# A change to a kernel

A Trainium2 kernel in Tile. Each change is traced through the code before it is run; then its result is given, and at the end why.

## The inputs

From the reference program:

~~~python
kernel_name = 'mk_xattn_ffn_d1_seqx_r4_fa3e8d'
~~~

The reference program's inputs, by name, type and shape:

~~~text
x: float32 [8, 256, 512]
fside_S2_0: float32 [256]
ctx_2048: float32 [8, 256, 512]
L0_xattn_k: float32 [32, 512]
L0_ffn_gate_w: float32 [8, 512]
L0_ffn_shared_wg: float32 [704, 512]
L0_ffn_shared_wu: float32 [704, 512]
L0_ffn_shared_wd: float32 [512, 704]
L0_ffn_exp_wg: float32 [8, 352, 512]
L0_ffn_exp_wu: float32 [8, 352, 512]
L0_ffn_exp_wd: float32 [8, 512, 352]
~~~

## The kernel

This version passes the check below.

~~~python
from contextlib import ExitStack
import concourse.bass as bass
import concourse.tile as tile
from concourse import mybir
from concourse.masks import make_identity
from concourse._compat import with_exitstack
F32 = mybir.dt.float32
I32 = mybir.dt.int32
AF = mybir.ActivationFunctionType
ALU = mybir.AluOpType
AX = mybir.AxisListType
PE = mybir.EngineType.PE
P = 128
B, D, L = 8, 256, 512
NH = 8
H = D // NH
NT = 16
R = D // NT
NTOK = NT * P
NLB = L // P
NCHUNK = 4
TPC = NT // NCHUNK
TC = TPC * P
NEXP = 8
FF = 352
F_TILES = [(0, 128), (128, 128), (256, 96)]
SFF = 2 * FF
NSF = 6
LAST = SFF % P
NGU = 2 * NLB * FF
NWD = len(F_TILES) * L
Q = 32
NQ = P // Q
HALVES = 2 * NTOK // P
CPE = NTOK // P
SQUARES = (7, 8, 9, 11, 12, 13, 14)
NPURE, NMIX, NCOND = 26, NEXP, 16
NSURE, NHALF = NPURE + NMIX, NMIX + NCOND
NBLK = NPURE + NHALF
HP = P // 2
SIN, SOUT = (0, 0, 1, 1), (0, 1, 1, 0)
BIN, BOUT = (1, 3, 0, 2), (0, 2, 1, 3)
STRAIGHT, TURNED = (6, 7, 4, 5, 3, 2, 5, 4), (2, 3)
TZ = [(d, d - 1) for d in STRAIGHT] + [(d - 1, d) for d in TURNED] + [(1, 0), (0, 1)]
NTZ = len(TZ) * HP
TZ_AT = {(0, 3): 0, (1, 3): 2, (0, 1): 4, (1, 2): 4, (0, 2): 6, (2, 3): 8}
TZ_10, TZ_01 = 10, 11
H9 = 10
EPS = 1e-5
CTXBUFS, TZBUFS = 5, 3
WARM, FILL = 5, 3
SCALE = 2.5
@with_exitstack
def tile_xattn_moe(
    ctx: ExitStack,
    tc: tile.TileContext,
    x: bass.AP,
    xv: bass.AP,
    cT: bass.AP,
    toep: bass.AP,
    skip: bass.AP,
    gwT: bass.AP,
    sgu: bass.AP,
    sd: bass.AP,
    egu: bass.AP,
    ed: bass.AP,
    out: bass.AP,
):
    nc = tc.nc
    V, G, A, T, S = nc.vector, nc.gpsimd, nc.scalar, nc.tensor, nc.sync
    ctx.enter_context(tc.manual_schedule())
    PS = bass.MemoryType.PSUM
    def pool(name, bufs=1, stack=ctx, **kw):
        return stack.enter_context(tc.tile_pool(name=name, bufs=bufs, **kw))
    shared_scope, conv_scope, ps_scope = ExitStack(), ExitStack(), ExitStack()
    const = pool("const")
    small = pool("small", 2)
    dram = pool("dram", space=bass.MemoryType.DRAM)
    rows = pool("rows", 4)
    shp = pool("shp", stack=shared_scope)
    cvp = pool("cvp", 3, stack=conv_scope, side="right")
    ps_acc = pool("ps_acc", 3, stack=ps_scope, space=PS)
    ps_tp = pool("ps_tp", 2, stack=ps_scope, space=PS)
    x1, x2, ctxT, tzs = {}, {}, {}, {}
    def load_tile(t):
        if t < NT:
            x1[t] = cvp.tile([P, L], F32, tag="x1", name=f"x1_{t}")
            S.dma_start(out=x1[t], in_=xv[t])
            ctxT[t] = cvp.tile([P, NLB + 2, B, R], F32, tag="ctx", name=f"ctxT_{t}", bufs=CTXBUFS)
            S.dma_start(out=ctxT[t], in_=cT[t])
    def load_residual(t):
        if 0 <= t < NT:
            x2[t] = shp.tile([P, L], F32, tag="x2", name=f"x2_{t}", bufs=9)
            S.dma_start(out=x2[t], in_=x[t])
    def load_toeplitz(h):
        if h < H:
            tzs[h] = cvp.tile([P, NTZ], F32, tag="tz", name=f"tz_{h}", bufs=TZBUFS)
            S.dma_start(out=tzs[h], in_=toep[h])
    load_tile(0)
    load_toeplitz(0)
    load_tile(1)
    load_toeplitz(1)
    ones = const.tile([P, P], F32, name="ones")
    G.memset(ones, 1.0)
    A.activation(const.tile([P, 1], F32, name="table_first"), ones[:, :1], AF.Sqrt)
    filler = rows.tile([P, 2 * P], F32, tag="xg", name="filler")
    G.memset(filler, 0.0)
    ident = const.tile([P, P], F32, name="ident")
    make_identity(nc, ident)
    skip_sb = const.tile([P, D], F32, name="skip_sb")
    S.dma_start(out=skip_sb, in_=skip.partition_broadcast(P))
    gw_sb = const.tile([P, NLB, 32], F32, name="gw_sb")
    G.memset(gw_sb, 0.0)
    S.dma_start(out=gw_sb[:, :, :NEXP], in_=gwT.rearrange("(k p) e -> p k e", p=P))
    load_tile(2)
    rank = const.tile([P, NEXP], F32, name="rank")
    base = const.tile([P, NEXP], F32, name="base")
    for e in range(NEXP):
        G.memset(rank[:, e : e + 1], float(NEXP - e))
        G.memset(base[:, e : e + 1], float(NTOK * e))
    upper = const.tile([P, P], F32, name="upper")
    G.memset(upper, 1.0)
    G.affine_select(
        out=upper,
        in_=upper,
        pattern=[[1, P]],
        compare_op=ALU.is_gt,
        fill=0.0,
        base=0,
        channel_multiplier=-1,
    )
    def iota(name, n, step, mult, base=0, dtype=F32):
        t = const.tile([P, n], dtype, name=name)
        G.iota(
            t,
            pattern=[[step, n]],
            base=base,
            channel_multiplier=mult,
            allow_small_or_imprecise_dtypes=True,
        )
        return t
    tokoff = iota("tokoff", NT, P, 1, base=-NTOK)
    lane = iota("lane", 1, 0, 1)
    place = const.tile([P, NEXP], F32, name="place")
    G.tensor_copy(place, base)
    xn_d = dram.tile([NTOK + P, L], F32, name="xn_d")
    xv_d = [dram.tile([P, L], F32, name=f"xv_d{t}") for t in range(NT)]
    cv_d = {t: dram.tile([P, L], F32, name=f"cv_d{t}") for t in SQUARES}
    NCOL = NEXP * CPE
    table = dram.tile([P * NCOL, 2], F32, name="table")
    zero = rows.tile([P, L], F32, tag="xg", name="zero")
    G.memset(zero, 0.0)
    S.dma_start(out=table.rearrange("(p c) f -> p (c f)", p=P), in_=zero[:, : 2 * NCOL])
    S.dma_start(out=xn_d[NTOK:, :], in_=zero)
    S.dma_start(out=out[NTOK:, :], in_=zero)
    entries = const.tile([P, NCHUNK, TPC, 2, 2], F32, name="entries")
    masks = []
    for n in range(2):
        G.tensor_copy(
            entries[:, :, :, n, 0], tokoff.rearrange("p (c i) -> p c i", c=NCHUNK)
        )
        masks.append(const.tile([P, 2 * TPC + 1, NEXP], F32, name=f"mask{n}"))
        G.memset(masks[n], 0.0)
    wsh = shp.tile([P, NLB, 2 * SFF], F32, name="wsh")
    wshd = shp.tile([P, NSF, L], F32, name="wshd")
    def load_shared():
        S.dma_start(out=wsh, in_=sgu)
        S.dma_start(
            out=wshd[:, : NSF - 1], in_=sd[: (NSF - 1) * P].rearrange("(t p) d -> p t d", p=P)
        )
        for half in range(2):
            S.dma_start(
                out=wshd[half * LAST : (half + 1) * LAST, NSF - 1], in_=sd[(NSF - 1) * P :]
            )
    def stats(mv, n, src):
        st = small.tile([P, V.BN_STATS_DIM], F32, tag="st", name=f"st{n}")
        V.bn_stats(st, src)
        V.bn_aggr(mv, st)
    eps = const.tile([P, 1], F32, name="eps")
    G.memset(eps, EPS)
    def root(n, var, scale):
        r = small.tile([P, 1], F32, tag="rstd", name=f"rstd{n}", bufs=3)
        A.activation(r, var, AF.Sqrt, scale=scale, bias=eps)
        return r
    def sums_of(src, scratch, n):
        mean = small.tile([P, 1], F32, tag="mean", name=f"mean{n}")
        var = small.tile([P, 1], F32, tag="var", name=f"var{n}")
        A.activation(scratch, src, AF.Identity, accum_out=mean)
        A.mul(mean, mean, -1.0 / L)
        A.activation(scratch, src, AF.Square, bias=mean, accum_out=var)
        return mean, var
    def bias_of(n, mean, r):
        nb = small.tile([P, 1], F32, tag="nb", name=f"nb{n}", bufs=3)
        A.mul(nb, mean, r)
        return r, nb
    def rstd_of(mv, n):
        r = root(n, mv[:, 1:2], 1.0)
        V.reciprocal(r, r)
        nb = small.tile([P, 1], F32, tag="nb", name=f"nb{n}", bufs=3)
        V.scalar_tensor_tensor(nb, mv[:, 0:1], -1.0, r, ALU.mult, ALU.mult)
        return r, nb
    def normed(xn, src, rb):
        A.activation(xn, src, AF.Identity, scale=rb[0], bias=rb[1])
    def transposed(dst, src, n):
        pt = ps_tp.tile([P, NLB, P], F32, tag="tp", name=f"pt{n}")
        for k in range(NLB):
            T.transpose(pt[:, k, :], src[:, k * P : (k + 1) * P], ident)
        A.copy(dst, pt)
    vT, convT, xfT, xn1, xn2 = {}, {}, {}, {}, {}
    def make_first_vT():
        vT[0] = cvp.tile([P, NLB, B, R], F32, tag="vT", name="vT_0")
        xn = xn1.pop(0)
        pt = ps_tp.tile([P, NLB, P], F32, tag="tp", name="ptv_0")
        for mb in range(NLB):
            k = BIN.index(mb)
            T.transpose(pt[:, k, :], xn[:, k * P : (k + 1) * P], ident)
        first = BIN.index(0)
        for at in slice(first, first + 1), slice(0, first), slice(first + 1, NLB):
            A.copy(vT[0][:, at].rearrange("p k b r -> p k (b r)"), pt[:, at])
    def make_vT(t):
        vT[t] = cvp.tile([P, NLB, B, R], F32, tag="vT", name=f"vT_{t}")
        transposed(vT[t].rearrange("p k b r -> p k (b r)"), xn1.pop(t), f"v_{t}")
    xq = {}
    def quarters(key, rows_d):
        xq[key] = cvp.tile([P, NQ, P], F32, tag="xq", name=f"xq_{key[0]}{key[1]}", bufs=3)
        for q in range(NQ):
            S.dma_start(
                out=xq[key][q * Q : (q + 1) * Q],
                in_=rows_d[:, q * P : (q + 1) * P].rearrange("(c b) m -> b c m", b=Q),
            )
    def squares_T(dst, key):
        V.transpose(
            dst.rearrange("p k (c b) -> p c k b", b=Q),
            xq.pop(key).rearrange("p c (k a) -> p c k a", a=Q),
        )
    ahead = {}
    def first_sums(t):
        if t >= NT:
            return
        xn1[t] = cvp.tile([P, NQ, NLB, Q], F32, tag="xn1", name=f"xn1_{t}", bufs=2)
        ahead[t] = sums_of(x1[t], xn1[t].rearrange("p s k a -> p (s k a)"), f"1_{t}")
    def first_root(t):
        mean, var = ahead[t]
        ahead[t] = mean, root(f"1_{t}", var, 1.0 / L)
    def first_norm(t):
        mean, r = ahead.pop(t)
        V.reciprocal(r, r)
        rb = bias_of(f"1_{t}", mean, r)
        xn = xn1.pop(t)
        normed(xn, x1.pop(t).rearrange("p (k s a) -> p s k a", s=NQ, a=Q), rb)
        A.dma_start(out=xv_d[t], in_=xn.rearrange("p s k a -> p (s k a)"))
    def square_vT(t):
        vT[t] = cvp.tile([P, NLB, B, R], F32, tag="vT", name=f"vT_{t}")
        squares_T(vT[t].rearrange("p k b r -> p k (b r)"), ("v", t))
    def second_norm(t, rb):
        xn = cvp.tile([P, L], F32, tag="xn2", name=f"xn2_{t}", bufs=2)
        normed(xn, x2[t], rb)
        A.dma_start(out=xn_d[t * P : (t + 1) * P, :], in_=xn)
        if t < NT - 1:
            return
        xn2[t] = cvp.tile([P, NLB, NQ, Q], F32, tag="xn1", name="xn2_kqa", bufs=2)
        A.copy(xn2[t], xn.rearrange("p (q k a) -> p k q a", q=NQ, a=Q))
    def xfT_of(t):
        c, i = divmod(t, TPC)
        if i == 0:
            xfT[c] = shp.tile([P, NLB, TPC, P], F32, tag="xfT", name=f"xfT_{c}", bufs=2)
        return xfT[c][:, :, i, :]
    def square_xfT(t):
        squares_T(xfT_of(t), ("f", t))
    def make_xfT(t):
        transposed(xfT_of(t), xn2.pop(t).rearrange("p k q a -> p (k q a)"), f"f_{t}")
    kvs, kss, boths = {}, {}, {}
    def head_cols(h):
        t, hh = divmod(h, 2)
        return t, slice(hh * NH, (hh + 1) * NH)
    def make_kv(h):
        if h >= H:
            return
        t, cols = head_cols(h)
        kv = cvp.tile([P, NLB, B, NH, NH], F32, tag="kv", name=f"kv_{h}")
        for mb in range(NLB):
            at = BIN.index(mb)
            G.tensor_tensor(
                kv[:, mb],
                vT[t][:, at, :, cols].unsqueeze(2).to_broadcast([P, B, NH, NH]),
                ctxT[t][:, at, :, cols].unsqueeze(3).to_broadcast([P, B, NH, NH]),
                ALU.mult,
            )
        kvs[h] = kv
        if h >= H9:
            ks = rows.tile([P, L], F32, tag="xg", name=f"ks_{h}")
            flat = kv.rearrange("p k b j i -> p k (b j i)")
            G.tensor_tensor(ks, flat[:, 0], flat[:, 1], ALU.add)
            td = cvp.tile([P, 2, P], F32, tag="td", name=f"td_{h}", bufs=2)
            tb = tzs[h][:, : 4 * P].rearrange("p (n m q) -> p n m q", n=2, m=2)
            G.tensor_tensor(td, tb[:, :, 0], tb[:, :, 1], ALU.subtract)
            kss[h] = ks, td
    def conv_products(h):
        kv, tz = kvs.pop(h).rearrange("p k b j i -> p k (b j i)"), tzs.pop(h)
        nine = h >= H9
        if nine:
            ks, td = kss.pop(h)
            same = ps_acc.tile([P, 2, L], F32, tag="acc", name=f"same_{h}")[:, 0]
        pss = {
            n: ps_acc.tile([P, 2, B, NH, NH], F32, tag="acc", name=f"cv_{h}_{n}")
            for n in ((1, 0) if nine else (0, 1))
        }
        places = [BOUT.index(lb) for lb in range(NLB)]
        banks = [pss[n // 2][:, n % 2].rearrange("p b j i -> p (b j i)") for n in places]
        half = slice(0, HP), slice(HP, P)
        whole = slice(0, P)
        total = [1, 2, 2, 3] if nine else [1, 2, 3, 4]
        left = [[n] * 2 for n in total]
        def product(lb, w, x, cols=whole):
            here = [n for n in range(2) if cols.start <= n * HP < cols.stop]
            first = left[lb][here[0]] == total[lb]
            for n in here:
                left[lb][n] -= 1
            T.matmul(
                banks[lb][cols],
                lhsT=w,
                rhs=x,
                start=first,
                stop=left[lb][here[0]] == 0,
            )
        def of(at, n=2, rows=whole):
            return tz[rows, at * HP : (at + n) * HP]
        def diagonal():
            for lb in range(NLB):
                product(lb, of(TZ_01 if SIN[lb] else TZ_10, 1), kv[:, lb], half[1 - SOUT[lb]])
            for lb in range(NLB):
                rows = half[SIN[lb]]
                at = TZ_10 if SIN[lb] else TZ_01
                product(lb, of(at, 1, rows), kv[rows, lb], half[SOUT[lb]])
        if h == 0:
            order = [(0, 1), (0, 2), (0, 3), (1, 2), (1, 3), None, (2, 3)]
        elif not nine:
            order = [None, (0, 2), (1, 2), (0, 1), (0, 3), (1, 3), (2, 3)]
        else:
            order = [(0, 1), (2, 3)]
            T.matmul(same, lhsT=of(TZ_AT[0, 2]), rhs=ks, start=True, stop=True)
            again, turned = [
                rows.tile([P, L], F32, tag="xg", name=f"{name}_{h}") for name in ("same", "turned")
            ]
            for n in range(2):
                A.copy(turned[half[n]], same[half[1 - n]])
            A.copy(again, same)
            boths[h] = {2: again, 3: turned}
        for pair in order:
            if pair is None:
                diagonal()
            else:
                mb, lb = pair
                product(lb, of(TZ_AT[pair]), kv[:, mb])
        if nine:
            product(3, td[:, 0], kv[:, 0])
            diagonal()
            product(2, td[:, 1], kv[:, 1])
        return pss
    def weigh(h, n, ps):
        t, cols = head_cols(h)
        if t not in convT:
            convT[t] = cvp.tile([P, NLB, B, R], F32, tag="conv", name=f"convT_{t}")
        for i, lb in enumerate(BOUT[2 * n : 2 * n + 2]):
            if lb in boths.get(h, ()):
                bank = ps[:, i].rearrange("p b j i -> p (b j i)")
                V.tensor_tensor(bank, bank, boths[h].pop(lb), ALU.add)
        prod = cvp.tile([P, 2 * B, NH, NH], F32, tag="prod", name=f"prod_{h}_{n}", bufs=1)
        two = slice(2 * n, 2 * n + 2)
        V.tensor_tensor(
            prod,
            ps.rearrange("p k b j i -> p (k b) j i"),
            ctxT[t][:, 2 + 2 * n : 4 + 2 * n, :, cols]
            .rearrange("p k b i -> p (k b) i")
            .unsqueeze(2)
            .to_broadcast([P, 2 * B, NH, NH]),
            ALU.mult,
        )
        V.tensor_reduce(
            convT[t][:, two, :, cols].rearrange("p k b j -> p (k b) j"), prod, AX.X, ALU.add
        )
    skips, sums = {}, {}
    BY_HEAD = "p k b (h i) -> p (k b h) i"
    def skip_products(t):
        if t >= NT:
            return
        s = cvp.tile([P, NLB, B, R], F32, tag="skip", name=f"skip_{t}")
        G.tensor_tensor(s, vT[t], ctxT[t][:, :NLB], ALU.mult)
        flat = s.rearrange("p k b r -> p (k b) r")
        G.tensor_tensor(
            flat,
            flat,
            skip_sb[:, t * R : (t + 1) * R].unsqueeze(1).to_broadcast([P, NLB * B, R]),
            ALU.mult,
        )
        skips[t] = s
    def skip_sum(t):
        if t >= NT:
            return
        n = 2 * B * 2
        sums[t] = small.tile([P, 3 * n], F32, tag="w", name=f"w_{t}")
        V.tensor_reduce(
            sums[t][:, : 2 * n], skips[t].rearrange(BY_HEAD, i=NH), AX.X, ALU.add
        )
    def skip_turn(t):
        if t >= NT:
            return
        n = 2 * B * 2
        for half in range(2):
            A.copy(
                sums[t][half * HP : (half + 1) * HP, 2 * n :],
                sums[t][(1 - half) * HP : (2 - half) * HP, :n],
            )
    def skip_spread(t):
        if t >= NT:
            return
        G.tensor_tensor(
            skips[t].rearrange(BY_HEAD, i=NH),
            ctxT[t][:, 2:].rearrange(BY_HEAD, i=NH),
            sums.pop(t)[:, 2 * B * 2 :].unsqueeze(2).to_broadcast([P, NLB * B * 2, NH]),
            ALU.mult,
        )
    def add_skip(t):
        V.tensor_tensor(convT[t], convT[t], skips.pop(t), ALU.add)
    res = {}
    def residual_T(t):
        pt = ps_tp.tile([P, NLB, P], F32, tag="tp", name=f"ptr_{t}")
        for k in range(NLB):
            T.transpose(pt[:, k, :], convT[t][:, k].rearrange("p b r -> p (b r)"), ident)
        res[t] = pt
    def residual_squares(t):
        rt = rows.tile([P, NQ, NLB, Q], F32, tag="xT", name=f"rt_{t}", bufs=3)
        V.transpose(
            rt,
            convT[t].rearrange("p k b r -> p k (b r)").rearrange("p k (j b) -> p j k b", b=Q),
        )
        S.dma_start(out=cv_d[t], in_=rt.rearrange("p j k a -> p (j k a)"))
        rd = rows.tile([P, NQ, NLB, Q], F32, tag="xT", name=f"rd_{t}", bufs=3)
        for j in range(NQ):
            S.dma_start(
                out=rd[j * Q : (j + 1) * Q].rearrange("p i k a -> p i (k a)"),
                in_=cv_d[t][:, j * P : (j + 1) * P].rearrange("(i b) m -> b i m", b=Q),
            )
        res[t] = rd.rearrange("p i k a -> p (i k a)")
    def add_residual(t):
        if t not in SQUARES:
            add_residual_T(t)
            return
        V.tensor_tensor(x2[t], x2[t], res.pop(t), ALU.add)
    def add_residual_T(t):
        ps = res.pop(t).rearrange("p k (i a) -> p k i a", a=Q)
        v = x2[t].rearrange("p (i k a) -> p k i a", i=NQ, a=Q)
        V.tensor_tensor(v, v, ps, ALU.add)
    lg, plT, picks = {}, {}, {}
    scatters = []
    def route_logits(c):
        pl = ps_tp.tile([P, TC], F32, tag="tp", name=f"pl_{c}")
        for k in range(NLB):
            T.matmul(
                pl[32 * k : 32 * (k + 1)],
                lhsT=gw_sb[:, k, :],
                rhs=xfT[c][:, k].rearrange("p i t -> p (i t)"),
                start=True,
                stop=True,
            )
        lg[c] = small.tile([P, TC], F32, tag="lg", name=f"lg_{c}")
        A.copy(lg[c], pl)
    def route_T(c):
        plT[c] = ps_tp.tile([P, TPC, P], F32, tag="tp", name=f"plT_{c}")
        for i in range(TPC):
            T.transpose(plT[c][:, i, :], lg[c][:, i * P : (i + 1) * P], ident)
    shape = [P, TPC, NEXP]
    def along(t):
        return t.unsqueeze(2).to_broadcast(shape)
    def route_scores(c):
        logit = small.tile(shape, F32, tag="logit", name=f"logit_{c}")
        V.tensor_reduce(
            logit,
            plT[c].rearrange("p i (k e) -> p i e k", k=NLB)[:, :, :NEXP, :],
            AX.X,
            ALU.add,
        )
        A.activation(plT[c][:, :, :NEXP], logit, AF.Sigmoid)
    def route_pick(c):
        def rt(name, s=shape, dtype=F32):
            return small.tile(s, dtype, tag=name, name=f"{name}_{c}")
        ps = plT.pop(c)
        def pt(n, m=NEXP):
            return ps[:, :, 32 * n : 32 * n + m]
        score, left, key = pt(0), pt(1), pt(2)
        best = rt("best", [P, TPC])
        top, sel = [], []
        for n in range(2):
            src = left if n else score
            top.append(rt(f"top{n}", [P, TPC]))
            sel.append(rt(f"sel{n}"))
            V.tensor_reduce(top[n], src, AX.X, ALU.max)
            V.tensor_tensor(key, src, along(top[n]), ALU.is_equal)
            V.tensor_tensor(key, key, rank.unsqueeze(1).to_broadcast(shape), ALU.mult)
            V.tensor_reduce(best, key, AX.X, ALU.max)
            V.tensor_tensor(sel[n], key, along(best), ALU.is_equal)
            if n == 0:
                V.scalar_tensor_tensor(left, sel[0], -2.0, score, ALU.mult, ALU.add)
        second, den = pt(3, 1)[:, :, 0], ps[:, :, 3 * 32 + 1]
        V.tensor_reduce(second, left, AX.X, ALU.max)
        V.tensor_tensor(den, top[0], second, ALU.add)
        V.tensor_scalar(den, den, 1e-20, 1.0 / SCALE, ALU.add, ALU.mult)
        V.reciprocal(den, den)
        entry = entries[:, c]
        for n in range(2):
            V.tensor_tensor(entry[:, :, n, 1], top[n], den, ALU.mult)
        mask = masks[c % 2]
        V.tensor_tensor(key, key, along(best), ALU.is_equal)
        V.tensor_tensor(mask[:, TPC : 2 * TPC], sel[0], key, ALU.add)
        picks[c] = (sel, entry, mask)
    ranks = {}
    def route_ranks(c):
        _, _, mask = picks[c]
        ps = ps_tp.tile([P, TPC + 1, NEXP], F32, tag="tp", name=f"rk_{c}")
        for n in range(TPC + 1):
            T.matmul(
                ps.rearrange("p i e -> p (i e)"),
                lhsT=ones if n else upper,
                rhs=mask[:, TPC - n : 2 * TPC + 1 - n].rearrange("p i e -> p (i e)"),
                start=(n == 0),
                stop=(n == TPC),
            )
        ranks[c] = ps
    def route_places(c):
        def rt(name, s=shape, dtype=F32):
            return small.tile(s, dtype, tag=name, name=f"{name}_{c}")
        sel, entry, _ = picks.pop(c)
        ps = ranks.pop(c)
        pos = ps[:, :TPC]
        V.tensor_tensor(pos, pos, place.unsqueeze(1).to_broadcast(shape), ALU.add)
        V.tensor_tensor(place, place, ps[:, TPC], ALU.add)
        for n in range(2):
            at, to = rt("at"), rt(f"to{n}", [P, TPC], I32)
            V.tensor_tensor(at, pos, sel[n], ALU.mult)
            with nc.allow_low_precision(reason="whole numbers below 2**14"):
                V.tensor_reduce(to, at, AX.X, ALU.add)
            for i in range(TPC):
                ins = G.indirect_dma_start(
                    out=table,
                    out_offset=bass.IndirectOffsetOnAxis(ap=to[:, i : i + 1], axis=0),
                    in_=entry[:, i, n, :],
                    in_offset=None,
                    bounds_check=P * NCOL - 1,
                    oob_is_err=True,
                )
                tc.declare_no_dep(ins.ins, group="table", reason="no two rows have one place")
                tc.add_to_no_dep_group("table", ins.ins)
                scatters.append(ins)
    hTs = {}
    owed = []
    def up_step(c, ft):
        if ft == 0:
            hTs[c] = shp.tile([P, NSF, TC], F32, tag="hT", name=f"hT_{c}")
        rhs = [xfT[c][:, k].rearrange("p i t -> p (i t)") for k in range(NLB)]
        pair = ps_acc.tile([P, 2, TC], F32, tag="acc", name=f"gu_{c}_{ft}")
        def product(n, m0, m):
            ps = pair[:, n]
            for k in range(NLB):
                T.matmul(
                    ps, lhsT=wsh[:, k, m0 : m0 + m], rhs=rhs[k], start=(k == 0), stop=(k == NLB - 1)
                )
            return ps
        if ft < NSF - 1:
            w = P
            g = product(0, ft * 2 * P, P)
            u = product(1, ft * 2 * P + P, P)
        else:
            w = LAST
            g = product(0, ft * 2 * P, 2 * w)
            u = g[w:]
        sg = shp.tile([P, TC], F32, tag="sg", name=f"sg_{c}_{ft}", bufs=2)
        A.activation(sg[:w], g[:w], AF.Sigmoid)
        def rest():
            V.tensor_tensor(sg[:w], sg[:w], g[:w], ALU.mult)
            if ft < NSF - 1:
                V.tensor_tensor(hTs[c][:, ft, :], sg, u, ALU.mult)
                return
            for half in range(2):
                V.tensor_tensor(
                    by_half(hTs[c][half * w : (half + 1) * w, ft], half),
                    by_half(sg[:w], half),
                    by_half(u, half),
                    ALU.mult,
                )
        owed.append(rest)
    def by_half(a, half):
        return a.rearrange("p (i h t) -> p i h t", h=2, t=P)[:, :, half]
    pair, both = [], []
    def down_step(c, i):
        t = c * TPC + i
        if i % 2 == 0:
            both.append(ps_acc.tile([P, 2, L], F32, tag="acc", name=f"dn_{t}"))
        ps = both[-1][:, i % 2]
        for ft in range(NSF - 1):
            T.matmul(
                ps,
                lhsT=hTs[c][:, ft, i * P : (i + 1) * P],
                rhs=wshd[:, ft, :],
                start=(ft == 0),
                stop=False,
            )
        pair.append((t, ps))
        if i % 2 == 0:
            return
        for half, (tt, pp) in enumerate(pair):
            at = slice(half * LAST, (half + 1) * LAST)
            j = tt - c * TPC
            T.matmul(
                pp,
                lhsT=hTs[c][at, NSF - 1, j * P : (j + 1) * P],
                rhs=wshd[at, NSF - 1, :],
                start=False,
                stop=True,
            )
        ready = pair[:]
        pair.clear()
        def rest():
            for tt, pp in ready:
                V.tensor_tensor(x2[tt], pp, x2[tt], ALU.add)
                S.dma_start(out=out[tt * P : (tt + 1) * P, :], in_=x2[tt])
        owed.append(rest)
    def down_steps(c, i, n):
        for j in range(i, i + n):
            down_step(c, j)
    steps = []
    for c in range(NCHUNK):
        steps += [(8 * c + 10, up_step, c, ft) for ft in range(NSF)]
        n = 2 if c < NCHUNK - 2 else 1
        steps += [(8 * c + 10, down_steps, c, i, n) for i in range(0, TPC, n)]
    def settle():
        while owed:
            owed.pop(0)()
    def g(name, s, dtype=F32):
        return const.tile(s, dtype, name=name)
    def block_experts():
        V.tensor_tensor(place, place, base, ALU.subtract)
        counts = small.tile([P, TC], F32, tag="lg", name="counts")
        full = counts[:, : NEXP * CPE].rearrange("p (e i) -> p e i", i=CPE)
        V.tensor_tensor(
            full,
            place.unsqueeze(2).to_broadcast([P, NEXP, CPE]),
            thresh.unsqueeze(1).to_broadcast([P, NEXP, CPE]),
            ALU.is_gt,
        )
        nblk = g("nblk", [P, NEXP])
        V.tensor_reduce(nblk, full, AX.X, ALU.add)
        V.tensor_scalar_max(nblk, nblk, 1.0)
        ends = g("ends", [P, 2 * NEXP])
        V.tensor_copy(ends[:, 0:1], nblk[:, 0:1])
        for e in range(1, NEXP):
            V.tensor_tensor(ends[:, e : e + 1], ends[:, e - 1 : e], nblk[:, e : e + 1], ALU.add)
        gap = g("gap", [P, NEXP])
        V.tensor_scalar(gap, nblk, -1.0, float(CPE), ALU.mult, ALU.add)
        V.memset(gap[:, NEXP - 1 :], 1000.0)
        full_k = [P, NPURE, NEXP]
        past = counts[:, : NEXP * NPURE].rearrange("p (k e) -> p k e", e=NEXP)
        V.tensor_tensor(
            past,
            blockno.unsqueeze(2).to_broadcast(full_k),
            ends[:, :NEXP].unsqueeze(1).to_broadcast(full_k),
            ALU.is_ge,
        )
        ek = g("ek", [P, NPURE], I32)
        with nc.allow_low_precision(reason="whole numbers below 8"):
            V.tensor_reduce(ek, past[:, :, : NEXP - 1], AX.X, ALU.add)
        V.tensor_tensor(past, past, gap.unsqueeze(1).to_broadcast(full_k), ALU.mult)
        col = g("col", [P, NPURE])
        V.tensor_reduce(col, past, AX.X, ALU.add)
        V.tensor_tensor(col, col, blockno, ALU.add)
        pick = g("pick", [P, NPURE])
        V.tensor_scalar(pick, col, lane, None, ALU.is_equal)
        return ek, pick, nblk, ends
    def half_experts(nblk, ends):
        odd = g("odd", [P, NEXP])
        V.scalar_tensor_tensor(odd, nblk, -float(P), place, ALU.mult, ALU.add)
        V.tensor_scalar(odd, odd, float(HP), None, ALU.is_gt)
        V.tensor_scalar(ends[:, :NEXP], ends[:, :NEXP], 2.0, None, ALU.mult)
        V.tensor_scalar(nblk, nblk, 2.0, None, ALU.mult)
        begin = g("begin", [P, 1])
        V.tensor_scalar_max(begin, ends[:, NEXP - 1 : NEXP], 2.0 * NPURE)
        for e in range(NEXP):
            at = NEXP + e
            V.tensor_tensor(
                ends[:, at : at + 1],
                ends[:, at - 1 : at] if e else begin,
                odd[:, e : e + 1],
                ALU.add,
            )
        skip_by = g("skip_by", [P, 2 * NEXP])
        most = NEXP - 1
        V.tensor_scalar(skip_by[:, :NEXP], nblk, -1.0, float(HALVES), ALU.mult, ALU.add)
        V.tensor_tensor(skip_by[:, NEXP:-1], skip_by[:, :most], nblk[:, 1:], ALU.add)
        V.tensor_tensor(skip_by[:, NEXP:-1], skip_by[:, NEXP:-1], odd[:, :most], ALU.subtract)
        turn = skip_by[:, most:NEXP]
        V.tensor_scalar(turn, turn, nblk[:, 0:1], ends[:, most:NEXP], ALU.add, ALU.add)
        V.tensor_scalar(turn, turn, begin, -float(HALVES * NEXP), ALU.subtract, ALU.add)
        V.memset(skip_by[:, -1:], 4096.0)
        segs = [P, NHALF, 2 * NEXP]
        past = small.tile([P, TC], F32, tag="lg", name="past_half")[:, : NHALF * 2 * NEXP]
        past = past.rearrange("p (i e) -> p i e", e=2 * NEXP)
        V.tensor_tensor(
            past,
            halfno.unsqueeze(2).to_broadcast(segs),
            ends.unsqueeze(1).to_broadcast(segs),
            ALU.is_ge,
        )
        V.tensor_tensor(past, past, skip_by.unsqueeze(1).to_broadcast(segs), ALU.mult)
        half = g("half", [P, NHALF])
        V.tensor_reduce(half, past, AX.X, ALU.add)
        V.tensor_tensor(half, half, halfno, ALU.add)
        experts = [P, NHALF, NEXP - 1]
        V.tensor_tensor(
            past[:, :, : NEXP - 1],
            half.unsqueeze(2).to_broadcast(experts),
            expert_thresh.unsqueeze(1).to_broadcast(experts),
            ALU.is_ge,
        )
        eh = g("eh", [P, NHALF], I32)
        with nc.allow_low_precision(reason="whole numbers below 8"):
            V.tensor_reduce(eh, past[:, :, : NEXP - 1], AX.X, ALU.add)
        any_half = g("any_half", [P, 2, NHALF])
        for n in range(2):
            V.tensor_scalar(any_half[:, n], half, float(-n), lane2, ALU.add, ALU.is_equal)
        first_half = g("first_half", [P, NEXP])
        V.tensor_scalar(first_half, first_block, lane, None, ALU.is_equal)
        used = g("used", [P, 1], I32)
        V.tensor_copy(used, ends[:, 2 * NEXP - 1 :])
        return eh, any_half, first_half, used
    def load_table():
        tab = const.tile([P, P, 2], F32, name="tab")
        second, first = slice(HP, P), slice(0, HP)
        by_block = table.rearrange("(k b) f -> k b f", b=P)
        most = P - 16
        for p0, p1, to, k0, half in (
            (0, P, first, 0, second),
            (0, most, second, 1, first),
            (most, P - 1, second, most + 1, first),
            (P - 1, P, second, 0, first),
        ):
            ins = S.dma_start(out=tab[p0:p1, to], in_=by_block[k0 : k0 + p1 - p0, half])
            for s in scatters:
                tc.add_manual_dep(
                    ins.ins,
                    s.ins.name,
                    mybir.DependencyInfo(
                        mybir.DependencyClass.Sync, mybir.DependencyReason.DATA
                    ),
                    reason="the table's rows come from all of them",
                )
        return tab
    row = g("row", [P, NBLK], I32)
    second_row = g("second_row", [HP, NMIX], I32)
    gate = g("gate", [P, NBLK])
    def lay_rows(to, ps, name, at=slice(0, P)):
        spare = g(name, [P, to.shape[1]])
        V.tensor_scalar(spare[at], ps, 0.0, lane[at], ALU.is_equal, ALU.mult)
        V.scalar_tensor_tensor(to, ps, float(NTOK), spare[at], ALU.add, ALU.add)
    def slots(tab, pick):
        ps = ps_tp.tile([P, 2, NPURE], F32, tag="tp", name="slots_ps")
        for f in range(2):
            T.matmul(ps[:, f, :], lhsT=tab[:, :, f], rhs=pick, start=True, stop=True)
        lay_rows(row[:, :NPURE], ps[:, 0, :], "spare")
        V.tensor_copy(gate[:, :NPURE], ps[:, 1, :])
    def half_slots(any_half, first_half):
        ps = ps_tp.tile([P, 3, NHALF], F32, tag="tp", name="halves_ps")
        halves = [slice(n * HP, (n + 1) * HP) for n in range(2)]
        for f in range(2):
            for n in range(2):
                T.matmul(
                    ps[halves[0], f],
                    lhsT=tab[:, halves[n], f],
                    rhs=any_half[:, n],
                    start=(n == 0),
                    stop=(n == 1),
                )
        for at, f, to in ((1, 0, 0), (1, 1, 1), (0, 0, 2)):
            T.matmul(
                ps[halves[at], to, :NMIX],
                lhsT=tab[:, halves[1], f],
                rhs=first_half,
                start=True,
                stop=True,
            )
        for n, m in enumerate((NHALF, NMIX)):
            at, cols = halves[n], slice(NPURE, NPURE + m)
            lay_rows(row[at, cols], ps[at, 0, :m], f"spare_{n}", at)
            V.tensor_copy(gate[at, cols], ps[at, 1, :m])
        lay_rows(second_row, ps[halves[0], 2, :NMIX], "spare_2", halves[0])
    def first_of_all(t):
        mv = small.tile([P, V.BN_AGGR_DIM], F32, tag="mv", name=f"mvp_{t}")
        stats(mv, f"p_{t}", x1[t])
        xn1[t] = cvp.tile([P, L], F32, tag="xn1", name=f"xn1_{t}", bufs=2)
        r = root(f"p_{t}", mv[:, 1:2], 1.0)
        V.reciprocal(r, r)
        V.tensor_scalar(xn1[t], x1.pop(t), mv[:, 0:1], r, ALU.subtract, ALU.mult)
    first_of_all(0)
    warm = ps_acc.tile([P, 2, L], F32, tag="acc", name="warm")[:, 0, : 2 * P]
    def fill(n):
        for _ in range(n):
            T.matmul(warm, lhsT=ones, rhs=filler, start=True, stop=True)
    fill(WARM)
    make_first_vT()
    fill(FILL)
    make_kv(0)
    first_of_all(1)
    make_kv(1)
    skip_products(0)
    lane2 = iota("lane2", 1, 0, 2)
    blockno = iota("blockno", NPURE, 1, 0)
    halfno = iota("halfno", NHALF, 1, 0, base=2 * NPURE)
    thresh = iota("thresh", CPE, P, 0, base=P)
    expert_thresh = iota("expert_thresh", NEXP - 1, HALVES, 0, base=HALVES)
    first_block = iota("first_block", NEXP, CPE, 0, base=-1)
    G.memset(first_block[:, 0:1], float(P - 1))
    todo = iter(steps)
    done = 0
    def step():
        nonlocal done
        _, f, *a = next(todo)
        f(*a)
        done += 1
    for h in range(H):
        t, odd = divmod(h, 2)
        load_toeplitz(h + 2)
        if not odd:
            load_tile(t + 3)
            load_residual(t - 1)
        elif t == NT - 1:
            load_residual(t)
        if h == 3:
            load_shared()
        if odd and t + 2 < NT:
            first_root(t + 2)
        c, r = divmod(h - 10, 8)
        if c >= 0 and r == 2:
            route_scores(c)
        settle()
        pss = conv_products(h)
        if h > 1 and not odd:
            skip_turn(t)
        if not odd:
            first_sums(t + 2)
        elif t + 2 < NT:
            first_norm(t + 2)
            quarters(("v", t + 2), xv_d[t + 2])
        nine, picks_here = h >= H9, c >= 0 and r == 2
        if not nine:
            weigh(h, 0, pss[0])
        if odd and t > 0:
            add_residual(t - 1)
            mv = small.tile([P, V.BN_AGGR_DIM], F32, tag="mv", name=f"mv_{h}")
            stats(mv, f"2_{t}", x2[t - 1])
            rt = root(f"2_{t}", mv[:, 1:2], 1.0)
            V.reciprocal(rt, rt)
            nb = small.tile([P, 1], F32, tag="nb", name=f"nb2_{t}", bufs=3)
            V.tensor_scalar(nb, mv[:, 0:1], rt, -1.0, ALU.mult, ALU.mult)
            second_norm(t - 1, (rt, nb))
            quarters(("f", t - 1), xn_d[(t - 1) * P : t * P, :])
        if not odd and t > 0:
            add_skip(t - 1)
            if t - 1 in SQUARES:
                residual_squares(t - 1)
            if t + 1 < NT:
                square_vT(t + 1)
            if t > 1 and not picks_here:
                square_xfT(t - 2)
        if picks_here:
            route_pick(c)
        if c >= 0 and r == 4:
            route_places(c)
        if nine:
            weigh(h, 1, pss[1])
            weigh(h, 0, pss[0])
            if picks_here:
                square_xfT(t - 2)
        else:
            weigh(h, 1, pss[1])
        if odd or h == 0:
            skip_sum(t + odd)
        if h == 0:
            skip_turn(0)
        if h == 0:
            make_vT(1)
        if h == 0:
            make_kv(2)
        if not odd:
            skip_spread(t)
        if h > 0:
            make_kv(h + 2)
        if not odd:
            skip_products(t + 1)
        while done < h - 9 + h // (H - 1) and steps[done][0] <= h:
            settle()
            step()
        if not odd and t > 0 and t - 1 not in SQUARES:
            residual_T(t - 1)
        if c >= 0:
            if r == 0:
                route_logits(c)
            if r == 1:
                route_T(c)
            if r == 3:
                route_ranks(c)
    last_t, last_c = NT - 1, NCHUNK - 1
    settle()
    add_skip(last_t)
    square_xfT(last_t - 1)
    step()
    residual_T(last_t)
    settle()
    add_residual(last_t)
    mv = small.tile([P, V.BN_AGGR_DIM], F32, tag="mv", name="mv_last")
    stats(mv, "2_last", x2[last_t])
    second_norm(last_t, rstd_of(mv, "_last"))
    step()
    make_xfT(last_t)
    conv_scope.close()
    wgu_pool = pool("wgu", side="right", reuse_waits="tile")
    wgu_sb = wgu_pool.tile([P, NEXP, NGU], F32, name="wgu_sb")
    for e in range(NEXP):
        S.dma_start(out=wgu_sb[:, e], in_=egu[e])
    step()
    assert done == len(steps) - NSF - TPC
    route_logits(last_c)
    settle()
    step()
    route_T(last_c)
    route_scores(last_c)
    route_pick(last_c)
    settle()
    step()
    route_ranks(last_c)
    route_places(last_c)
    ek, pick, nblk, ends = block_experts()
    eh, any_half, first_half, used = half_experts(nblk, ends)
    tab = load_table()
    settle()
    for n in range(3):
        step()
        settle()
    step()
    slots(tab, pick)
    half_slots(any_half, first_half)
    settle()
    xn_q = xn_d.rearrange("t (q l) -> (t q) l", q=NQ)
    xgs, xTs, eks = {}, {}, {}
    late = []
    def send_late():
        while late:
            send, *half = late.pop()
            send(*half)
    picked_ds = {}
    def rows_in(b):
        return P if b < NSURE else HP
    def gather(b):
        n = rows_in(b)
        own = rows if b < NSURE else spare
        picked = own.tile([P, L], F32, tag="picked", name=f"picked_{b}", bufs=2 if b < NSURE else 1)
        G.indirect_dma_start(
            out=picked[:n],
            out_offset=None,
            in_=xn_d,
            in_offset=bass.IndirectOffsetOnAxis(ap=row[:n, b : b + 1], axis=0),
            bounds_check=NTOK + P - 1,
            oob_is_err=True,
        )
        picked_d = dram.tile([n, L], F32, name=f"picked_d_{b}")
        S.dma_start(out=picked_d, in_=picked[:n])
        picked_ds[b] = picked_d
    def bring(b):
        n, picked_d = rows_in(b), picked_ds.pop(b)
        xgs[b] = (rows if b < NSURE else spare).tile([P, NQ, P], F32, tag="xg", name=f"xg_{b}")
        for q in range(NQ):
            S.dma_start(
                out=xgs[b][q * Q : (q + 1) * Q, : n // Q],
                in_=picked_d[:, q * P : (q + 1) * P].rearrange("(c b) m -> b c m", b=Q),
            )
    def load_ek(b):
        i = b - NPURE
        e = nc.values_load(
            ek[0:1, b : b + 1] if i < 0 else eh[0:1, i : i + 1], engines=[PE], min_val=0,
            max_val=NEXP - 1 if i >= 0 else min(b, NEXP - 1),
            skip_runtime_bounds_check_because="an expert is a count of at most seven",
        )
        eks[b] = [(slice(0, P if i < 0 else HP), e)]
        if 0 <= i < NMIX:
            eks[b].append((slice(HP, P), i))
    def weights(sb, b, e, at, n):
        most = NEXP if b >= NPURE else min(b + 1, NEXP)
        w = sb[:, :most].rearrange("p e f -> p (e f)")
        at = e * sb.shape[2] + at
        return w[:, at : at + n] if isinstance(e, int) else w[:, bass.ds(at, n)]
    def block_T(b):
        own = (rows, 3) if b < NSURE else (spare, 1)
        nq = rows_in(b) // Q
        xTs[b] = own[0].tile([P, NLB, NQ, Q], F32, tag="xT", name=f"xT_{b}", bufs=own[1])
        V.transpose(
            xTs[b][:, :, :nq].rearrange("p k c b -> p c k b"),
            xgs.pop(b)[:, :nq].rearrange("p c (k a) -> p c k a", a=Q),
        )
    AHEAD = 2
    FIRST = 7
    seq = list(range(NPURE))
    for i in range(NMIX):
        seq.insert(FIRST + i + i // 4 * 4, NPURE + i)
    for k in range(AHEAD + 3):
        gather(seq[k])
        if k:
            bring(seq[k - 1])
    for k in range(AHEAD):
        load_ek(seq[k])
    for k in range(TPC):
        step()
        settle()
        if k <= AHEAD:
            block_T(seq[k])
    ps_scope.close()
    shared_scope.close()
    wd_pool = pool("wd", reuse_waits="tile")
    wd_sb = wd_pool.tile([P, NEXP, NWD], F32, name="wd_sb")
    def load_wd(e):
        if e >= NEXP:
            return
        wde = wd_sb[:, e].rearrange("p (t d) -> p t d", d=L)
        S.dma_start(
            out=wde[:, 0:2, :], in_=ed[e, 0 : 2 * P].rearrange("(t p) d -> p t d", p=P)
        )
        S.dma_start(out=wde[: FF - 2 * P, 2, :], in_=ed[e, 2 * P : FF])
    for e in range(AHEAD):
        load_wd(e)
    blk = pool("blk", 3, reuse_waits="tile")
    ps_y = pool("ps_y", 2, space=PS, reuse_waits="tile")
    ps_b = pool("ps_b", 2, space=PS, reuse_waits="tile")
    spare = pool("spare", reuse_waits="tile")
    ps_spare = pool("ps_spare", space=PS, reuse_waits="tile")
    NF = len(F_TILES)
    hs, hTb = {}, {}
    def block_up(k, last):
        n = rows_in(k)
        ps = (ps_b if k < NSURE else ps_spare).tile([P, 2, L], F32, tag="up", name=f"up_{k}")
        for m in range(2):
            for j in range(NLB):
                for at, e in eks[k]:
                    T.matmul(
                        ps[at, m, :FF],
                        lhsT=xTs[k][:, j].rearrange("p c b -> p (c b)")[:, at],
                        rhs=weights(wgu_sb, k, e, (m * NLB + j) * FF, FF),
                        start=(j == 0),
                        stop=(j == NLB - 1),
                    )
        hk = (blk if k < NSURE else spare).tile([P, FF], F32, tag="h", name=f"h_{k}")
        A.activation(hk[:n], ps[:n, 0, :FF], AF.Sigmoid)
        V.tensor_tensor(hk[:n], hk[:n], ps[:n, 0, :FF], ALU.mult)
        xTs.pop(k)
        if not last:
            V.tensor_tensor(hk[:n], hk[:n], ps[:n, 1, :FF], ALU.mult)
            hs[k] = hk
            return
        hp = blk.tile([P, NF, NQ, Q], F32, tag="hp", name=f"hp_{k}", bufs=1)
        for q0, q1, n in ((0, NQ - 1, NF), (NQ - 1, NQ, NF - 1)):
            squares = slice(q0 * NF * Q, (q0 * NF + (q1 - q0) * n) * Q)
            V.tensor_tensor(
                hp[:, :n, q0:q1].rearrange("p t q a -> p q t a"),
                hk[:, squares].rearrange("p (q t a) -> p q t a", t=n, a=Q),
                ps[:, 1, squares].rearrange("p (q t a) -> p q t a", t=n, a=Q),
                ALU.mult,
            )
        hs[k] = hp
    def last_hT(k):
        hp = hs.pop(k).rearrange("p t q a -> p (t q a)")
        pt = ps_y.tile([P, NF, P], F32, tag="dn", name=f"hT_ps_{k}")
        hT = blk.tile([P, NF, NQ, Q], F32, tag="hT", name=f"hTb_{k}")
        for ft, (f0, fw) in enumerate(F_TILES):
            T.transpose(pt[:fw, ft], hp[:, f0 : f0 + fw], ident)
        A.copy(hT[:, : NF - 1].rearrange("p t c b -> p t (c b)"), pt[:, : NF - 1])
        V.tensor_copy(hT[:fw, NF - 1].rearrange("p c b -> p (c b)"), pt[:fw, NF - 1])
        hTb[k] = hT
    def block_hT(k):
        hk = hs.pop(k)
        hT = (blk if k < NSURE else spare).tile([P, NF, NQ, Q], F32, tag="hT", name=f"hTb_{k}")
        for c in range(rows_in(k) // Q):
            for q in range(NQ):
                n = min(NF, FF // Q - q * NF)
                V.transpose(
                    hT[q * Q : (q + 1) * Q, :n, c],
                    hk[c * Q : (c + 1) * Q, q * NF * Q : (q * NF + n) * Q].rearrange(
                        "p (t a) -> p t a", a=Q
                    ),
                )
        hTb[k] = hT
    def block_down(k):
        if k < NSURE:
            ps = ps_y.tile([P, L], F32, tag="dn", name=f"y_{k}")
        else:
            ps = ps_spare.tile([P, 2, L], F32, tag="up", name=f"y_{k}")[:, 0]
        hT = hTb.pop(k)
        for ft, (_, fw) in enumerate(F_TILES):
            for at, e in eks[k]:
                T.matmul(
                    ps[at],
                    lhsT=hT[:fw, ft].rearrange("p c b -> p (c b)")[:, at],
                    rhs=weights(wd_sb, k, e, ft * L, L)[:fw],
                    start=(ft == 0),
                    stop=(ft == NF - 1),
                )
        y = (blk if k < NSURE else spare).tile([P, L], F32, tag="y", name=f"ys_{k}", bufs=4 if k < NSURE else 1)
        n = rows_in(k)
        A.activation(y[:n], ps[:n], AF.Copy, scale=gate[:n, k : k + 1])
        def send(at, index, col):
            G.indirect_dma_start(
                out=out,
                out_offset=bass.IndirectOffsetOnAxis(
                    ap=index[: at.stop - at.start, col : col + 1], axis=0
                ),
                in_=y[at],
                in_offset=None,
                bounds_check=NTOK + P - 1,
                oob_is_err=True,
                compute_op=ALU.add,
            )
        send(eks[k][0][0], row, k)
        if len(eks[k]) > 1:
            late.append((send, slice(HP, P), second_row, k - NPURE))
    more = nc.values_load(
        used[0:1, 0:1], min_val=2 * NPURE, max_val=2 * NPURE + NHALF,
        skip_runtime_bounds_check_because="the rows fill at most so many halves",
    )
    def rest_of_blocks():
        with tc.If(more > 2 * NPURE + NMIX):
            for b in range(NSURE, NBLK):
                gather(b)
                bring(b)
                load_ek(b)
                block_T(b)
                block_up(b, False)
                block_hT(b)
                block_down(b)
    last = NSURE - 1
    for k in range(NSURE):
        if k + AHEAD < NSURE:
            load_ek(seq[k + AHEAD])
            if k > 0:
                block_T(seq[k + AHEAD])
        load_wd(k + AHEAD)
        if k + AHEAD + 3 < NSURE:
            gather(seq[k + AHEAD + 3])
        if k + AHEAD + 2 < NSURE:
            bring(seq[k + AHEAD + 2])
        send_late()
        if k == FIRST - 1:
            rest_of_blocks()
        block_up(seq[k], k == last)
        if k < last:
            block_hT(seq[k])
        if 2 <= k < last - 1:
            block_down(seq[k - 2])
        if k >= last - 2:
            block_down(seq[k - 1])
    last_hT(seq[last])
    block_down(seq[last])
def _orders():
    import numpy as np
    l = np.arange(L).reshape(NLB, 2, HP)
    ins = [l[mb, ::-1] if SIN[mb] else l[mb] for mb in BIN]
    outs = [l[lb, ::-1] if SOUT[lb] else l[lb] for lb in BOUT]
    ins, outs = [np.concatenate(o).reshape(L) for o in (ins, outs)]
    return ins, outs, outs.reshape(NLB, NQ, Q).transpose(1, 0, 2).reshape(L)
def _laid_out(a):
    import numpy as np
    def by_quarter(w):
        return w.reshape(NQ, NLB, Q, -1).transpose(1, 0, 2, 3).reshape(L, -1)
    ins, outs, rows = _orders()
    a = {n: v[..., rows] if v.shape[-1] == L and n != "L0_xattn_k" else v for n, v in a.items()}
    a["L0_ffn_shared_wd"], a["L0_ffn_exp_wd"] = (
        a["L0_ffn_shared_wd"][rows],
        a["L0_ffn_exp_wd"][:, rows],
    )
    ins, outs = np.argsort(rows)[ins], np.argsort(rows)[outs]
    lag = np.arange(HP)[None, :] - np.arange(HP)[:, None]
    padded = np.concatenate([np.zeros((H, P), np.float32), a["L0_xattn_k"]], axis=1)
    toep = np.concatenate(
        [
            np.concatenate([padded[:, P + d * HP + lag] for d in above_below], axis=1)
            for above_below in TZ
        ],
        axis=2,
    )
    x = a["x"].reshape(B, NT, R, L).transpose(1, 0, 2, 3).reshape(NT, P, L)
    c = a["ctx_2048"].reshape(B, NT, R, L)
    c = np.concatenate([c[..., ins], c[..., outs[2 * P :]]], axis=-1).reshape(B, NT, R, NLB + 2, P)
    g, u = a["L0_ffn_shared_wg"].T, a["L0_ffn_shared_wu"].T
    cols = [w[:, f : f + P] for f in range(0, SFF, P) for w in (g, u)]
    sgu = np.concatenate(cols, axis=1)
    sgu = by_quarter(sgu).reshape(NLB, P, 2 * SFF).transpose(1, 0, 2)
    gu = np.stack([a["L0_ffn_exp_wg"], a["L0_ffn_exp_wu"]], axis=1)
    gu = gu.reshape(NEXP, 2, FF, NQ, NLB, Q).transpose(0, 3, 5, 1, 4, 2)
    nf = len(F_TILES)
    squares = [q * nf + t for t in range(nf) for q in range(NQ) if q * nf + t < FF // Q]
    order = [s * Q + a for s in squares for a in range(Q)]
    return {
        "x": x,
        "xv": x[..., ins],
        "cT": c.transpose(1, 4, 3, 0, 2),
        "toep": toep,
        "skip": a["fside_S2_0"],
        "gwT": by_quarter(a["L0_ffn_gate_w"].T),
        "sgu": sgu,
        "sd": a["L0_ffn_shared_wd"].T,
        "egu": gu.reshape(NEXP, P, NGU),
        "ed": a["L0_ffn_exp_wd"].transpose(0, 2, 1)[:, order],
    }
def kernel(**inputs):
    import numpy as _np
    import concourse.bacc as _bacc
    from concourse.bass_utils import run_bass_kernel_spmd as _run
    given = _laid_out({n: _np.asarray(v) for n, v in inputs.items()})
    nc = _bacc.Bacc("TRN2", target_bir_lowering=False, num_devices=1)
    arrays, args = {}, []
    for name, a in given.items():
        a = _np.ascontiguousarray(a)
        arrays[f"in_{name}_dram"] = a
        args.append(
            nc.dram_tensor(
                f"in_{name}_dram", a.shape, mybir.dt.from_np(a.dtype), kind="ExternalInput"
            ).ap()
        )
    args.append(nc.dram_tensor("out_0_dram", (NTOK + P, L), F32, kind="ExternalOutput").ap())
    with tile.TileContext(nc) as tc:
        tile_xattn_moe(tc, *args)
    r = _run(nc, [arrays], core_ids=[0])
    o = r.results[0]["out_0_dram"][:NTOK, _np.argsort(_orders()[2])].reshape(NT, B, R, L)
    return _np.ascontiguousarray(o.transpose(1, 0, 2, 3)).reshape(B, D, L)
~~~

## The check

Each version is built for the chip and then run in the instruction-level simulator with its race detector on. The run must end, and the outputs must be finite and agree with the reference within bounds. A version can fail by a data race, a semaphore race, a deadlock, NaN or inf, wrong values, a read of memory that it has not written, or a refusal by the build. The simulator fills memory that was never written with NaN and refuses most reads of bytes that still belong to an earlier tile. Tile gives a tile its slot at its first write; tiles of one tag take their slots in the order in which the code first writes them, while other ready work may be reordered; a deadlock over slots is found when the kernel is built.

## Change 1, to the kernel above

~~~diff
--- before.py
+++ after.py
@@ -309,29 +309,41 @@
         banks = [pss[n // 2][:, n % 2].rearrange("p b j i -> p (b j i)") for n in places]
         half = slice(0, HP), slice(HP, P)
         whole = slice(0, P)
-        total = [1, 2, 2, 3] if nine else [1, 2, 3, 4]
-        left = [[n] * 2 for n in total]
+        others = [0, 1, 1, 2] if nine else [0, 1, 2, 3]
+        total = [[n + 1 + (half_of != SOUT[lb]) for half_of in range(2)] for lb, n in enumerate(others)]
+        left = [list(n) for n in total]
         def product(lb, w, x, cols=whole):
             here = [n for n in range(2) if cols.start <= n * HP < cols.stop]
-            first = left[lb][here[0]] == total[lb]
+            first = left[lb][here[0]] == total[lb][here[0]]
             for n in here:
                 left[lb][n] -= 1
-            T.matmul(
+            return T.matmul(
                 banks[lb][cols],
                 lhsT=w,
                 rhs=x,
                 start=first,
-                stop=left[lb][here[0]] == 0,
+                stop=all(left[lb][n] == 0 for n in here),
             )
         def of(at, n=2, rows=whole):
             return tz[rows, at * HP : (at + n) * HP]
         def diagonal():
+            def corner(lb, same_in, same_out):
+                n = SIN[lb] if same_in else 1 - SIN[lb]
+                at = TZ_01 if (n == 0) == (same_in == same_out) else TZ_10
+                cols = half[SOUT[lb] if same_out else 1 - SOUT[lb]]
+                return product(lb, of(at, 1, half[n]), kv[half[n], lb], cols)
             for lb in range(NLB):
-                product(lb, of(TZ_01 if SIN[lb] else TZ_10, 1), kv[:, lb], half[1 - SOUT[lb]])
+                ins = corner(lb, False, False)
             for lb in range(NLB):
-                rows = half[SIN[lb]]
-                at = TZ_10 if SIN[lb] else TZ_01
-                product(lb, of(at, 1, rows), kv[rows, lb], half[SOUT[lb]])
+                corner(lb, True, True)
+            tc.add_manual_dep(
+                T.nop().ins,
+                ins.ins.name,
+                mybir.DependencyInfo(mybir.DependencyClass.Sync, mybir.DependencyReason.DATA),
+                reason="two halves of the array add to one place of a bank",
+            )
+            for lb in range(NLB):
+                corner(lb, True, False)
         if h == 0:
             order = [(0, 1), (0, 2), (0, 3), (1, 2), (1, 3), None, (2, 3)]
         elif not nine:
~~~

### Trace

1. The diff has one hunk, inside `conv_products`.
- `others`/`total`/`left`: the matmul count per bank becomes a count per half of the output partitions.
- `first` and `stop` in `product`: read the per-half counts; `product` now returns the instruction.
- `diagonal`: the K=128 product into `half[1 - SOUT[lb]]` is split into two K=64 corners, giving three loops of four matmuls. A `T.nop()` with a manual Sync dependency on `ins` stands before the third loop.
- Touched: PSUM tag `acc` (`cv_{h}_0`, `cv_{h}_1`, two banks each), `tz` blocks 10 and 11, `kv`, the PE queue and its semaphore.

2. Are the weights and operands the same as before? `TZ[10] = (1, 0)` holds lag block 1 in rows 0:64 and block 0 in rows 64:128. `TZ[11] = (0, 1)` holds the reverse.
- lb 0, 1 (SIN 0). Old first loop: `TZ_01 if SIN[lb] else TZ_10` gives TZ_10 on all rows. New (F,F): n=1, `(n == 0)` False against True, so TZ_10 rows 64:128, block 0. New (T,F): n=0, True against False, so TZ_10 rows 0:64, block 1. Together these are the old product. New (T,T): n=0, True against True, so TZ_01 rows 0:64; the old second loop had TZ_01 on `half[0]`.
- lb 2, 3 (SIN 1). Old first loop: TZ_01 on all rows. (F,F): n=0, TZ_01 rows 0:64. (T,F): n=1, False against False, so TZ_01 rows 64:128. (T,T): n=1, TZ_10 rows 64:128, equal to the old `TZ_10 if SIN[lb]`.
- Columns: (F,F) and (T,F) go to `half[1 - SOUT]`, (T,T) to `half[SOUT]`, as before.
The sums are algebraically unchanged, and every byte read was already read under the same names.

3. Is each operand legal? `lhsT` is [64, 64] and `rhs` is `kv[half[n], lb]`, [64, 512]. Both start at partition 0 or both at 64. The output is 64 partitions of one bank, 512 fp32, starting at 0 or 64. The Trainium skill's "TensorE: Matmul & The Clock Gate" requires row and column position to match those start partitions, at 0/32/64/96, and they do.

4. Do the counts reach zero? `total[lb][half] = others + 1 + (half != SOUT)`.
- Not nine: lb0 [1,2], lb1 [3,2], lb2 [4,3], lb3 [4,5]. Whole products: lb1 gets (0,1); lb2 gets (0,2),(1,2); lb3 gets (0,3),(1,3),(2,3). That is 0,1,2,3, matching `others`.
- Nine: lb0 [1,2], lb1 [3,2], lb2 [3,2], lb3 [3,4]. Whole products: lb1 (0,1); lb2 `td[:, 1]`; lb3 (2,3) and `td[:, 0]`. That is 0,1,1,2.
Each half gets exactly its total.

5. Start and stop flags, by hand.
- h = 1..9, diagonal first. lb0: (F,F) into half 1 starts (2==2), (T,T) into half 0 starts and stops, (T,F) into half 1 accumulates and stops. lb1: (F,F) half 0 starts, (T,T) half 1 starts, (T,F) leaves [1,1], then whole (0,1) has `first` 1==3 False and stops. lb3: half 1 starts, half 0 starts, left [3,3], three whole products close it.
- h = 0: whole products come first. lb2: (0,2) starts both halves, (1,2) leaves [2,1]; (F,F) half 0, (T,T) half 1 stops, (T,F) half 0 stops. lb3: (0,3) starts, left reaches [1,1] after the diagonal, (2,3) stops.
- h = 10..31: lb1 started by (0,1), lb3 by (2,3). lb2 is started per half in the diagonal, left [1,1], and closed by `td[:, 1]`.
The Trainium skill's "PSUM — Partial Sum Buffer" says a starting matmul clears the written-bits only on the quadrants it writes. The (T,T) start on one half therefore leaves the open group on the other half intact, and no start falls inside an open group of its own half.

6. Which row tiles meet in one bank? `places = [0, 2, 1, 3]`, so the four lb are four distinct banks. The same PSUM page warns that two TensorE writes from different row tiles of one tiling mode into one bank and quadrant collide, and that software must synchronise them; it also quotes that different row tiles cannot share a bank at once. Rows and columns per matmul:
- Loop 1: lb0 rows 64:128, cols 64:128; lb1 rows 64:128, cols 0:64; lb2 rows 0:64, cols 0:64; lb3 rows 0:64, cols 64:128.
- Loop 2: lb0 rows 0:64, cols 0:64; lb1 rows 0:64, cols 64:128; lb2 rows 64:128, cols 64:128; lb3 rows 64:128, cols 0:64.
- Loop 3: lb0 rows 0:64, cols 64:128; lb1 rows 0:64, cols 0:64; lb2 rows 64:128, cols 0:64; lb3 rows 64:128, cols 64:128.
Inside one loop every bank differs. Loop 2 against loop 3: same bank, same row tile, so queue order suffices.

7. Loop 1 against loop 3: same bank, same quadrants, other row tile. This pair needs a real wait. `ins` is the last value of loop 1, the lb3 corner. The nop carries a Sync dependency on it, so PE's sequencer waits for that matmul's completion increment before issuing loop 3. The TensorE page states that matmuls start and end in program order, so completion of lb3 covers lb0 to lb2. The nop only waits here and signals nothing, so the warning about increments on a trailing nop does not apply. With `tc.manual_schedule()` in force, the nop sits between loops 2 and 3 as written. The `add_manual_dep` argument order matches `load_table`, where the waiter comes first. That closes the pair.

8. Loop 1 against loop 2: same bank, different row tile, no wait between them. For lb0 these are rows 64:128 into partitions 64:128 and rows 0:64 into partitions 0:64. The quadrants are disjoint for every lb, since `half[1 - SOUT]` and `half[SOUT]` never overlap. The measured collision unit in the cited page is bank times quadrant, and different quadrants of one bank ran clean for engine pairs. The stricter vendor quotation speaks of the whole bank for row tiles. A detector that goes by whole bank would flag this pair; by bank and quadrant it is clean. This stays a residual risk.

9. Neighbours. Whole products before loop 1 and after loop 3 use all 128 rows, so they share array rows with every corner and are not a disjoint row tile. The next head's tiles come from `acc` slots under Tile's release waits. The nop waits only on an earlier instruction of its own queue, which has already been issued, so no cycle forms. Whether the builder accepts `T.nop()` without arguments is not in the printed lines. No tile, pool or space changes, and no removed block carried a wait.

10. Weighing. Values, flags and operands check out. The riskiest new access is loop 3 adding from one row tile onto the place loop 1 wrote from the other; the `tc.add_manual_dep(T.nop().ins, ins.ins.name, ...)` Sync edge closes it. The possible faults, in order, are a whole-bank conflict between loops 1 and 2 and a refusal of the nop. Neither follows from the printed lines, so the forecast is a pass.

Verdict before the run: it passes the check (chance of passing: 60 in 100).

### Result

The version passed the check. It also gave the right result on a Trainium2 chip.

## Why change 1 passed

A near version failed with a data race:

~~~text
PsumBankConflict: PSUM bank conflict (core 0): PE WRITE(cv_0_0_251) and the earlier PE WRITE(cv_0_0_251) both use PSUM bank 2, partitions 64-95, and nothing orders them: the earlier instruction is PE instruction #22 and engine PE is only synchronized with PE instructions through #9. PSUM collision: two Tensor Engine matmuls from different row tiles (stationary operands at SBUF partitions 0 and 64, tiling mode 64x64) write the same PSUM bank quadrant (partitions 64-127 and 64-127) without ordering. The PE array runs different row tiles of one tiling mode concurrently; on trn2 this is NRT error 1004 (PSUM_COLLISION) at 4 or more fp32 columns per matmul and silently wrong sums at 1-2 columns.
[cut]
~~~

From that version to this one:

~~~diff
--- before.py
+++ after.py
@@ -318,5 +318,5 @@
             for n in here:
                 left[lb][n] -= 1
-            T.matmul(
+            return T.matmul(
                 banks[lb][cols],
                 lhsT=w,
@@ -328,10 +328,21 @@
             return tz[rows, at * HP : (at + n) * HP]
         def diagonal():
-            for same_in, same_out in ((True, True), (True, False), (False, False)):
-                for lb in range(NLB):
-                    n = SIN[lb] if same_in else 1 - SIN[lb]
-                    at = TZ_01 if (n == 0) == (same_in == same_out) else TZ_10
-                    cols = half[SOUT[lb] if same_out else 1 - SOUT[lb]]
-                    product(lb, of(at, 1, half[n]), kv[half[n], lb], cols)
+            def corner(lb, same_in, same_out):
+                n = SIN[lb] if same_in else 1 - SIN[lb]
+                at = TZ_01 if (n == 0) == (same_in == same_out) else TZ_10
+                cols = half[SOUT[lb] if same_out else 1 - SOUT[lb]]
+                return product(lb, of(at, 1, half[n]), kv[half[n], lb], cols)
+            for lb in range(NLB):
+                ins = corner(lb, False, False)
+            for lb in range(NLB):
+                corner(lb, True, True)
+            tc.add_manual_dep(
+                T.nop().ins,
+                ins.ins.name,
+                mybir.DependencyInfo(mybir.DependencyClass.Sync, mybir.DependencyReason.DATA),
+                reason="two halves of the array add to one place of a bank",
+            )
+            for lb in range(NLB):
+                corner(lb, True, False)
         if h == 0:
             order = [(0, 1), (0, 2), (0, 3), (1, 2), (1, 3), None, (2, 3)]
~~~

The risk is the split of the old 128-row product into `corner(lb, False, False)` and `corner(lb, True, False)`. Both add into `half[1 - SOUT[lb]]` of one bank, from opposite 64-row halves of the array. In the original kernel this was one matmul on `kv[:, lb]`, so no second row tile wrote there.

The rule stands in the message and in the Trainium skill's "PSUM — Partial Sum Buffer": writes from different row tiles of one tiling mode into one bank and quadrant collide unless ordered.

The near version issued both corners with no wait. Its message names `cv_0_0`, partitions 64-127, stationary operands at 0 and 64. That fits lb 0 of head 0. Counting from 1, 5 + 4 + 3 + 5 + 4 = 21 PE instructions precede its `(True, False)` corner, likely #22.

Here `return T.matmul(` yields `ins`, the lb 3 `(False, False)` corner, and `T.nop()` waits on it with a Sync edge before the third loop. Matmuls finish in program order (the Trainium skill's "TensorE: Matmul & The Clock Gate"), so lb 0 to 2 are covered.

The unwaited `(True, True)` corners write other quadrants. The message goes by bank quadrant, while the vendor quotation in the PSUM page forbids sharing the whole bank; the two disagree. The chip run gave the right result.

The trace in hindsight. The forecast was right. Step 7 decided it: it named the colliding pair, loop 1 against loop 3, and the Sync edge on the nop that orders them. Step 7 rested on unprinted behaviour: that `tc.manual_schedule()` keeps the nop between loops 2 and 3, and that the first argument of `add_manual_dep` is the waiter, inferred from `load_table`. Step 9 left acceptance of `T.nop()` open; the build accepted it. Step 8's residual risk, loops 1 and 2 sharing a bank unwaited (the first of the possible faults in step 10), stands in the passing version: the detector goes by quadrant and did not flag it, and the chip result was right.

To carry over. When a 128-row matmul is split into two 64-row matmuls that accumulate into the same PSUM bank and quadrants, check that the second waits on the completion of the first. Queue order on TensorE does not keep different row tiles of one tiling mode apart.
